# A change to a kernel

A Trainium2 kernel in raw Bass. Each change is traced through the code before it is run; then its result is given, and at the end why.

## The inputs

From the reference program:

~~~python
kernel_name = 'mk_gnn_ffn_d1_gnn_r8_b538a9'
_drawn_inputs = setup_inputs
def setup_inputs(seed: int=0):
    np.random.seed(seed)
    _w = jnp.asarray
    def _rec_inputs():
        import jax
        import jax.numpy as jnp
        _gk = jax.random.key(seed)
        x = -6.415e-05 + 1 * jax.random.normal(jax.random.fold_in(_gk, 1), (2500, 512), jnp.float32)
        src = jax.random.randint(jax.random.fold_in(_gk, 2), (80000,), 0, 2500, jnp.int32)
        dst = jax.random.randint(jax.random.fold_in(_gk, 3), (80000,), 0, 2500, jnp.int32)
        _o = jnp.argsort(dst, stable=True)
        src = src[_o]
        dst = dst[_o]
        return (x, src, dst)
    x, src, dst = _rec_inputs()
    def _L0_gnn_setup():
        import jax, jax.numpy as jnp
        import numpy as np
        N_NODES = 2500
        key = jax.random.key(seed)
        ks = jax.random.split(key, 6)
        d = 512
        E = 80000
        x = jax.random.normal(ks[0], (N_NODES, d), dtype=jnp.float32)
        edge_index = jax.random.randint(ks[1], (2, E), 0, N_NODES, dtype=jnp.int64)
        s = 1.0 / np.sqrt(d)
        W1 = jax.random.uniform(ks[2], (d, d), jnp.float32, -s, s)
        b1 = jax.random.uniform(ks[3], (d,), jnp.float32, -s, s)
        W2 = jax.random.uniform(ks[4], (d, d), jnp.float32, -s, s)
        b2 = jax.random.uniform(ks[5], (d,), jnp.float32, -s, s)
        return {'x': x, 'edge_index': edge_index, 'W1': W1, 'b1': b1, 'W2': W2, 'b2': b2}
    _L0_gnn_all = _L0_gnn_setup()
    _L0_gnn_in = {k: v for k, v in _L0_gnn_all.items() if k in ('W1', 'b1', 'W2', 'b2')}
    del _L0_gnn_all
    def _L0_ffn_setup():
        import jax, jax.numpy as jnp
        import numpy as np
        B, L, D, H, E, K = (8, 1024, 512, 256, 8, 2)
        SCALE = 0.02
        key = jax.random.key(seed)
        ks = jax.random.split(key, 6)
        return {'x': jax.random.normal(ks[0], (B, L, D), dtype=jnp.float32), 'Wg': jax.random.normal(ks[1], (D, E), dtype=jnp.float32) * SCALE, 'W1': jax.random.normal(ks[2], (E, D, H), dtype=jnp.float32) * SCALE, 'b1': jax.random.normal(ks[3], (E, H), dtype=jnp.float32) * SCALE, 'W2': jax.random.normal(ks[4], (E, H, D), dtype=jnp.float32) * SCALE, 'b2': jax.random.normal(ks[5], (E, D), dtype=jnp.float32) * SCALE}
    _L0_ffn_all = _L0_ffn_setup()
    _L0_ffn_in = {k: v for k, v in _L0_ffn_all.items() if k in ('Wg', 'W1', 'b1', 'W2', 'b2')}
    del _L0_ffn_all
    return {'x': x, 'src': src, 'dst': dst, 'L0_gnn_W1': _L0_gnn_in['W1'], 'L0_gnn_b1': _L0_gnn_in['b1'], 'L0_gnn_W2': _L0_gnn_in['W2'], 'L0_gnn_b2': _L0_gnn_in['b2'], 'L0_ffn_Wg': _L0_ffn_in['Wg'], 'L0_ffn_W1': _L0_ffn_in['W1'], 'L0_ffn_b1': _L0_ffn_in['b1'], 'L0_ffn_W2': _L0_ffn_in['W2'], 'L0_ffn_b2': _L0_ffn_in['b2']}
def setup_inputs(seed=0):
    import zlib
    import numpy as np
    out = dict(_drawn_inputs(seed))
    spreads = {}
    factors = {'L0_gnn_b1': 8.0, 'L0_gnn_b2': 3.601, 'L0_ffn_b1': 36.336, 'L0_ffn_b2': 6.562}
    for name, (base, spread) in spreads.items():
        noise = np.random.default_rng([zlib.crc32(name.encode()), seed]).standard_normal(out[name].shape)
        drawn = base * np.exp(spread * noise) if base else spread * noise
        out[name] = jnp.asarray(drawn.astype(out[name].dtype))
    for name, factor in factors.items():
        out[name] = (out[name] * factor).astype(out[name].dtype)
    return out
~~~

## The kernel

This version passes the check below. Parts that the changes do not touch are left out, as marked.

~~~python
from contextlib import ExitStack
import concourse.bass as bass
from concourse import mybir
F32 = mybir.dt.float32
F32R = mybir.dt.float32r
F16 = mybir.dt.float16
BF16 = mybir.dt.bfloat16
I32 = mybir.dt.int32
U32 = mybir.dt.uint32
ALU = mybir.AluOpType
ACT = mybir.ActivationFunctionType
AX = mybir.AxisListType
N, D, E = 2500, 512, 80000
P = 125
T = N // P
KC = D // 128
CH = 128
NCH = E // CH
CPP = NCH // P
W = 20
NW = N // W
MW = W * T
HW = W // 2
MH = MW // 2
KS = 4
SL = 2 * KS
FULL = 255
ROWS = 640
G = 5
GN = N // G
WG = NW // G
PARTS = 5
WP = WG // PARTS
TP = T // PARTS
LOOK = 6
RING = 4
NE, H, HC = 8, 256, 2
B = 256
NB = (2 * N + NE * (B - 1)) // B
MOST = -(-N // B)
NT = 2 * (NB + 1)
FAR = -1.0e4
EPS = 1e-5
ROUND = 12582912.0
def gnn_moe(nc, x, src, dst, gW1, gb1, gW2, gb2, Wg, eW1, eb1, eW2, eb2, out):
    ctx = ExitStack()
    with ctx:
        def sem(name):
            return ctx.enter_context(nc.semaphore(name))
        def allocator(stack):
            return lambda name, shape, dt: stack.enter_context(nc.sbuf_tensor(name, shape, dt))
        edge_rows = nc.dram_tensor("edge_rows", [ROWS, 2 * CH], F32).ap()
        spans_d = nc.dram_tensor("spans_d", [2, NCH], F32).ap()
        x2_d = nc.dram_tensor("x2_d", [N, D], F32).ap()
        xt_d = nc.dram_tensor("xt_d", [N, D], F32).ap()
        y_d = nc.dram_tensor("y_d", [NB * B, D], F32).ap()
        range_d = nc.dram_tensor("range_d", [1, 2 * NW + 1], I32).ap()
        counts_d = nc.dram_tensor("counts_d", [2, 128, T, N], BF16).ap()
# ... lines 59 to 152 left out
        eb1_col = sb("eb1_col", [128, NE * HC], F32)
        eb2_sb = sb("eb2_sb", [NE, D], F32)
# ... lines 155 to 157 left out
        end_i = sb("end_i", [1, NE], I32)
# ... lines 159 to 167 left out
        before = sb("before", [P, P], F16)
# ... lines 169 to 181 left out
        dest_tile16 = sb("dest_tile16", [P, 2 * T], F16)
        dest_row = sb("dest_row", [P, 2 * T], F16)
        iota_128 = sb("iota_128", [P, 128], F16)
        iota_nt = sb("iota_nt", [P, NT], F16)
        iota_n = sb("iota_n", [P, 2, T], F16)
        iota_p = sb("iota_p", [P, 1], F32)
        iota_k = sb("iota_k", [1, NB], F32)
        at_row = sb("at_row", [P, 2 * T, 128], F16)
        at_tile = sb("at_tile", [P, 2 * T, NT], F16)
        token_part = sb("token_part", [P, 2 * T, 2, NT], F16)
# ... lines 192 to 199 left out
        xT_hi, xT_lo = (sb(n, [128, KC, B], F32R) for n in ("xT_hi", "xT_lo"))
        he = sb("he", [128, HC, B], F32)
        he_hi, he_lo = (sb(n, [128, HC, B], F32R) for n in ("he_hi", "he_lo"))
        y = sb("y", [128, 2, 2, D], F32)
        work.close()
# ... lines 205 to 207 left out
        join.close()
        ffn.close()
        psum = ctx.enter_context(nc.psum_tensor("psum", [128, 8, 512], F32))
        WIN, AGG, SM = 0, 2, 6
        names = (
            "dst_in src_in next_blank next_in x_in_a x_in_b x_in_c x_in_d w1_in w2_in small_in tables spans_ready keys_ready "
            "spans_out spans_in rows_out idx_ready gathered rows_turned rows_used stats_ready std_ready xn_ready xn_hi_ready "
            "xn_lo_ready w_split flaws_ready flaws_done range_ready range_out range_in "
            "gen_cleared gen_turned gen_taken gen_free gen_ready gen_win gen_half gen_split gen_stored gen_saved counts_in rest_in "
            "hot_ready win_done counts_ready counts_final agg_main agg_done hT_hi_ready hT_ready mlp1_done relu_ready h1_split "
            "mlp2_done x2_ready std2_ready xt_ready res_in_a res_in_b res_sum x2_out_a x2_out_b xt_turned xt_T_ready gate_done "
            "gate_taken top_ready topi_ready dve_step act_step pool_step "
            "x2_landed route_tables chosen_ready ranked slots_known spread_ready spread_done tokens_ready shifted_ready exp_ready "
            "scores_ready scores_turned scores_T_ready "
            "ew_in_a ew_in_b w_hi_ready w_lo_ready eb_in xg_in_a xg_in_b x_now_ready turned xT_hi_ready xT_ready up_done "
            "gelu_ready he_ready down_done y0_taken y1_taken y_out_a y_out_b yb_in_a yb_in_b yb_in_c yb_in_d "
            "x2_back_in bias_done bias_added summed out_a out_b out_c out_d").split()
        S = {n: sem(n) for n in names}
        block = ctx.enter_context(nc.Block())
        x_tiles = x.rearrange("(p t) d -> p t d", t=T)
        x_in_sems = [S["x_in_a"], S["x_in_b"], S["x_in_c"], S["x_in_d"]]
        res_in = [S["res_in_a"], S["res_in_b"]]
        x2_out = [S["x2_out_a"], S["x2_out_b"]]
        ew_in = [S["ew_in_a"], S["ew_in_b"]]
        xg_in = [S["xg_in_a"], S["xg_in_b"]]
# ... lines 233 to 235 left out
        def stepper(eng, s):
            count = [0]
            def step(ins):
                ins.then_inc(s, 1)
                count[0] += 1
                eng.wait_ge(s, count[0])
            return step
        def mlp1_chunks(part):
            return {0: (0, 1), 1: (2, 3)}.get(part, ())
        def mlp2_tiles(part):
            return {3: (0, 1), 4: (2, 3)}.get(part, ())
        @block.sync
        def _(sp):
# ... lines 249 to 257 left out
            for t in range(T):
                if t == 4:
# ... lines 260 to 266 left out
                    sp.wait_ge(S["spans_out"], 16)
                    sp.dma_start(spans_b[:], spans_d.rearrange("(o a) c -> o a c", o=1).broadcast_to([NW, 2, NCH])).then_inc(S["spans_in"], 16)
                if t >= 4:
                    sp.wait_ge(S["xn_ready"], t - 3)
# ... lines 271 to 286 left out
            def store(g, tiles):
                for q in tiles:
                    n = 4 * g + q
                    rows = slice(n * P, (n + 1) * P)
                    sp.wait_ge(S["xt_ready"], n + 1)
                    sp.dma_start(x2_d[rows, :], x2[:, q % 2]).then_inc(x2_out[q % 2], 16)
                    sp.dma_start(xt_d[rows, :], xt[:, q]).then_inc(x2_out[q % 2], 16)
            def group_counts(n, g):
                return counts[:, g % 2], counts_d[n, :, :, g * GN:(g + 1) * GN]
            def load_expert(e):
                if e >= 2:
                    sp.wait_ge(S["w_hi_ready"], e - 1)
                    sp.wait_ge(S["w_lo_ready"], e - 1)
                sp.dma_start(w_raw[:, e % 2, 0].rearrange("p (k h) -> p k h", k=KC),
                             eW1[e].rearrange("(k p) h -> p k h", p=128)).then_inc(ew_in[e % 2], 16)
                sp.dma_start(w_raw[:, e % 2, 1].rearrange("p (k h) -> p k h", k=HC),
                             eW2[e].rearrange("(k p) h -> p k h", p=128)).then_inc(ew_in[e % 2], 16)
            for it in range(G + 3):
# ... lines 305 to 314 left out
                if 0 <= it - 1 < G:
                    with sp.If(flag > 0):
                        sp.wait_ge(S["agg_main"], it)
                        sp.dma_start(*group_counts(1, it - 1)).then_inc(S["rest_in"], 16)
                if it < G:
                    sp.wait_ge(S["counts_ready"], WG * (it + 1))
                    with sp.If(flag > 0):
                        sp.dma_start(*group_counts(0, it)).then_inc(S["counts_in"], 16)
                        sp.wait_ge(S["counts_in"], 16 * (it + 1))
                    sp.sem_inc(S["counts_final"], 1)
            for b in range(2):
                sp.wait_ge(x2_out[b], 32 * 2 * G)
            sp.sem_inc(S["x2_landed"], 1)
            for e in range(3, NE):
                load_expert(e)
            sp.wait_ge(S["gate_done"], T)
            sp.dma_start(eb1_col[:], eb1.rearrange("e (k p) -> p (e k)", p=128), allow_slow_non_contiguous=True).then_inc(S["eb_in"], 16)
            sp.dma_start(eb2_sb[:], eb2[:, :]).then_inc(S["eb_in"], 16)
            for k in range(NB):
                if k in (0, MOST + 1, 2 * MOST + 1):
                    if k == 0:
                        sp.wait_ge(S["w_hi_ready"], NE)
                        sp.wait_ge(S["w_lo_ready"], NE)
                    for n in range(8 * (k // MOST), min(8 * (k // MOST) + 8, T), 4):
                        sp.dma_start(x2_back[:, n:n + 4], x2_d[n * P:(n + 4) * P, :].rearrange("(n p) d -> p n d", p=P))\
                          .then_inc(S["x2_back_in"], 16)
                sp.wait_ge(S["y0_taken"], k + 2)
                sp.wait_ge(S["y1_taken"], k + 2)
                sp.dma_start(y_d[k * B:(k + 1) * B, :].rearrange("(i p) d -> p i d", p=128), y[:, k % 2]).then_inc(y_out[k % 2], 16)
            for n in range(T):
# ... lines 345 to 349 left out
        def _(pool):
            step = stepper(pool, S["pool_step"])
            small = dict(allow_small_or_imprecise_dtypes=True)
            pool.memset(dst_next[:, 0], N)
            pool.memset(dst_next[:, 1], -1).then_inc(S["next_blank"], 1)
# ... lines 355 to 379 left out
            def low_parts(a, b):
                for t in range(a, b):
                    pool.wait_ge(S["xn_hi_ready"], t + 1)
                    pool.tensor_tensor(xn_lo[:, t], xn[:, t % 2], xn_hi[:, t], ALU.subtract).then_inc(S["xn_lo_ready"], 1)
# ... lines 384 to 391 left out
            for n, (hi, lo, s) in enumerate(((W1_hi, W1_lo, S["w1_in"]), (W2_hi, W2_lo, S["w2_in"]))):
                pool.wait_ge(s, 16)
                step(pool.tensor_copy(hi[:], W_raw[:]))
                pool.tensor_tensor(lo[:], W_raw[:], hi[:].bitcast(F32), ALU.subtract).then_inc(S["w_split"], 1)
            def split_low(e):
                pool.wait_ge(ew_in[e % 2], 32 * (e // 2 + 1))
                pool.wait_ge(S["w_hi_ready"], e + 1)
                pool.tensor_tensor(w1_lo[e][:], w_raw[:, e % 2, 0].rearrange("p (k h) -> p k h", k=KC), w1_hi[e][:].bitcast(F32), ALU.subtract)
                pool.tensor_tensor(w2_lo[e][:], w_raw[:, e % 2, 1].rearrange("p (k h) -> p k h", k=HC), w2_hi[e][:].bitcast(F32), ALU.subtract)\
                    .then_inc(S["w_lo_ready"], 1)
# ... lines 402 to 414 left out
            for e in range(1, 3):
                split_low(e)
            pool.wait_ge(S["x2_landed"], 1)
            pool.wait_ge(S["gate_done"], T)
            pool.iota(iota_128[:], pattern=[[1, 128]], base=0, channel_multiplier=0, **small)
            pool.iota(iota_nt[:], pattern=[[1, NT]], base=0, channel_multiplier=0, **small)
            pool.iota(iota_n[:], pattern=[[0, 2], [1, T]], base=0, channel_multiplier=0, **small)
            pool.iota(iota_p[:], pattern=[[0, 1]], base=0, channel_multiplier=1, **small)
            pool.iota(iota_k[:], pattern=[[1, NB]], base=0, channel_multiplier=0, **small)
            pool.memset(ones16[:], 1.0)
            pool.memset(before[:], 1.0)
            step(pool.memset(goes_on[:], 1.0))
            pool.affine_select(out=before[:], in_=before[:], compare_op=ALU.is_gt, fill=0.0, base=0,
                               pattern=[[1, P]], channel_multiplier=-1)
            pool.affine_select(out=goes_on[:], in_=goes_on[:], compare_op=ALU.is_gt, fill=0.0, base=0,
                               pattern=[[0, NE], [1, T]], channel_multiplier=0).then_inc(S["route_tables"], 1)
            def gather(k):
                if k >= 2:
                    pool.wait_ge(S["x_now_ready"], k - 1)
                for i in range(2):
                    pool.indirect_dma_start(out=xg[:, k % 2, i], out_offset=None, in_=xt_d[:, :],
                                            in_offset=bass.IndirectOffsetOnAxis(ap=token_i[:, 2 * k + i:2 * k + i + 1], axis=0),
                                            bounds_check=N - 1).then_inc(xg_in[k % 2], 16)
            for e in range(3, NE - 1):
                split_low(e)
            pool.wait_ge(S["tokens_ready"], 1)
            for k in range(NB + 1):
                gather(k)
                if k == 1:
                    split_low(NE - 1)
            for b in range(2):
                pool.wait_ge(y_out[b], 16 * ((NB + 1 - b) // 2))
            for n in range(T):
                if n >= 4:
                    pool.wait_ge(S["summed"], n - 3)
                for c in range(2):
                    pool.indirect_dma_start(out=y_back[:, n % 4, c], out_offset=None, in_=y_d[:, :],
                                            in_offset=bass.IndirectOffsetOnAxis(ap=dest_i[:, c * T + n:c * T + n + 1], axis=0),
                                            bounds_check=NB * B - 1).then_inc(yb_in[n % 4], 16)
        @block.scalar
        def _(act):
            step = stepper(act, S["act_step"])
            for n, (raw, s) in enumerate(((gW1, S["w1_in"]), (gW2, S["w2_in"]))):
                if n:
                    act.wait_ge(S["w_split"], 1)
                act.dma_start(W_raw[:], raw.rearrange("(k p) n -> p k n", p=128)).then_inc(s, 16)
                if n == 0:
                    act.dma_start(Wg_sb[:], Wg.rearrange("(k p) e -> p k e", p=128)).then_inc(S["small_in"], 16)
                    act.dma_start(b1_col[:], gb1.rearrange("(k p) -> p k", p=128), allow_slow_non_contiguous=True).then_inc(S["small_in"], 16)
                    act.dma_start(b2_row[:], gb2.rearrange("(o n) -> o n", o=1).broadcast_to([P, D])).then_inc(S["small_in"], 16)
                    act.wait_ge(S["tables"], 2)
                    for t in range(T):
                        act.wait_ge(S["stats_ready"], t + 1)
                        act.activation(std1[:, t:t + 1], mv1[:, t, 1:2], ACT.Sqrt, bias=eps_t[0:P, 0:1]).then_inc(S["std_ready"], 1)
                        if t >= 1:
                            act.wait_ge(S["xn_ready"], t)
                            act.activation(xn_hi[:, t - 1], xn[:, (t - 1) % 2], ACT.Copy).then_inc(S["xn_hi_ready"], 1)
                    act.wait_ge(S["xn_ready"], T)
                    act.activation(xn_hi[:, T - 1], xn[:, (T - 1) % 2], ACT.Copy).then_inc(S["xn_hi_ready"], 1)
            act.wait_ge(S["small_in"], 48)
            def load_residual(g, q):
                n = 4 * g + q
                if n >= 2:
                    act.wait_ge(S["x2_ready"], n - 1)
                act.dma_start(x_res[:, q % 2], x[n * P:(n + 1) * P, :]).then_inc(res_in[q % 2], 16)
            def std2s(g, tiles):
                for q in tiles:
                    act.wait_ge(S["x2_ready"], 4 * g + q + 1)
                    act.activation(ln2[:, q % 2, 8:9], ln2[:, q % 2, 7:8], ACT.Sqrt, bias=eps_t[0:P, 0:1])\
                       .then_inc(S["std2_ready"], 1)
                    if q < 2:
                        load_residual(g, q + 2)
            def gate_rows(g, tiles):
                for q in tiles:
                    n = 4 * g + q
                    act.wait_ge(S["xt_turned"], n + 1)
                    if q == 0 and g + 1 < G:
                        act.wait_ge(S["h1_split"], 4 * (g + 2))
                    if q >= 2:
                        act.wait_ge(S["gate_done"], n - 1)
                    act.activation(h1[:, q % 2], psum[:, SM + q % 2, 0:KC * P], ACT.Copy).then_inc(S["xt_T_ready"], 1)
            def split_high(e):
                act.wait_ge(ew_in[e % 2], 32 * (e // 2 + 1))
                act.activation(w1_hi[e][:], w_raw[:, e % 2, 0].rearrange("p (k h) -> p k h", k=KC), ACT.Copy)
                act.activation(w2_hi[e][:], w_raw[:, e % 2, 1].rearrange("p (k h) -> p k h", k=HC), ACT.Copy).then_inc(S["w_hi_ready"], 1)
            for it in range(G + 3):
                g = it - 2
                for part in range(PARTS):
                    if 0 <= g < G and part == 0:
# ... lines 504 to 506 left out
                        for c in range(KC):
                            if c == 0 and g >= 1:
                                act.wait_ge(S["mlp1_done"], 4 * g)
                            act.activation(hT_hi[:, c], psum[:, AGG + c, 0:GN], ACT.Copy).then_inc(S["hT_hi_ready"], 1)
                    if part == 0 and 0 <= g - 1 < G:
                        std2s(g - 1, (2, 3))
# ... lines 513 to 518 left out
                    for j in range(WP):
                        if it < G:
# ... lines 521 to 525 left out
                            act.activation(counts[:, it % 2, :, place:place + W],
                                           psum[:, WIN + j % 2, 0:MW].rearrange("p (w h) -> p h w", w=W),
                                           ACT.Copy).then_inc(S["counts_ready"], 1)
                        if 0 <= it - 3 and (part, j) == (2, 2):
                            gate_rows(it - 3, (0, 1))
                        if 0 <= it - 3 and (part, j) == (3, 0):
                            gate_rows(it - 3, (2, 3))
                    if 0 <= g < G:
                        for m in mlp1_chunks(part):
# ... lines 535 to 537 left out
                            if m < 2 and g >= 2:
                                act.wait_ge(S["gate_done"], 4 * (g - 1))
                            if m == 0 and g >= 1:
                                act.wait_ge(S["mlp2_done"], 4 * g)
                            for half in (h1[:, m % 2], h1_hi[:, m]):
                                ins = act.activation(half, psum[:, SM + m % 2, 0:GN], ACT.Relu, bias=b1_col[:, m:m + 1])
                            ins.then_inc(S["relu_ready"], 1)
                        if part == 2:
                            load_residual(g, 0)
                            load_residual(g, 1)
            act.wait_ge(S["x2_landed"], 1)
            split_high(3)
            act.wait_ge(S["shifted_ready"], 1)
            act.activation(shifted[:], shifted[:], ACT.Exp)
            act.activation(share[:], share[:], ACT.Exp).then_inc(S["exp_ready"], 1)
            for e in range(4, NE):
                split_high(e)
            def take_block(k):
                act.wait_ge(xg_in[k % 2], 32 * (k // 2 + 1))
                if k >= 1:
                    act.wait_ge(S["turned"], 2 * k)
                act.activation(x_now[:], xg[:, k % 2], ACT.Copy).then_inc(S["x_now_ready"], 1)
            def turned_high(k):
                for i in range(2):
                    act.wait_ge(S["turned"], 2 * k + i + 1)
                    act.activation(xT_hi[:, :, i * 128:(i + 1) * 128], psum[:, i].rearrange("p (c n) -> p c n", c=KC), ACT.Copy)\
                       .then_inc(S["xT_hi_ready"], 1)
            take_block(0)
            turned_high(0)
            take_block(1)
            act.wait_ge(S["eb_in"], 32)
            act.wait_ge(S["slots_known"], 1)
            act.sem_inc(S["y1_taken"], 1)
            for k in range(NB):
                expert = act.value_load(expert_i[0:1, k:k + 1], min_val=0, max_val=NE - 1)
                for m in range(HC):
                    act.wait_ge(S["up_done"], HC * k + m + 1)
                    if k >= 1:
                        act.wait_ge(S["he_ready"], HC * (k - 1) + m + 1)
                    act.activation(he[:, m], psum[:, 2 + m, 0:B], ACT.Gelu, bias=eb1_col[:, bass.ds(expert * HC + m, 1)])\
                       .then_inc(S["gelu_ready"], 1)
                turned_high(k + 1)
                if k + 2 <= NB:
                    take_block(k + 2)
                act.wait_ge(S["down_done"], 2 * k + 2)
                if k >= 2:
                    act.wait_ge(y_out[k % 2], 16 * (k // 2))
                act.activation(y[:, k % 2, 1], psum[:, 5], ACT.Copy).then_inc(S["y1_taken"], 1)
        @block.vector
        def _(dve):
            step = stepper(dve, S["dve_step"])
            key_part, lo_part = edge_rows_sb[:, :, 0], edge_rows_sb[:, :, 1]
            dve.wait_ge(S["dst_in"], 16)
            dst_v = dst_i[:].rearrange("p (c e) -> p c e", c=CPP)
            src_v = src_i[:].rearrange("p (c e) -> p c e", c=CPP)
            dve.tensor_reduce(spans[:, 0], dst_v, AX.X, ALU.min)
            dve.tensor_reduce(spans[:, 1], dst_v, AX.X, ALU.max).then_inc(S["spans_ready"], 1)
            dve.wait_ge(S["src_in"], 16)
            step(dve.tensor_scalar(lo_part, src_v, 1.0 / T, 0.5 / T - 0.5, ALU.mult, ALU.add))
            step(dve.tensor_scalar(lo_part, lo_part, ROUND, ROUND, ALU.add, ALU.subtract))
            step(dve.scalar_tensor_tensor(edge_a[:], lo_part, -float(T), src_v, ALU.mult, ALU.add))
            dve.scalar_tensor_tensor(key_part, dst_v, float(T), edge_a[:], ALU.mult, ALU.add).then_inc(S["keys_ready"], 1)
            def normalise(t):
                dve.wait_ge(x_in_sems[t % 4], 16 * (t // 4 + 1))
                step(dve.bn_stats(stat1[:, t], x_in[:, t % 4]))
                dve.bn_aggr(mv1[:, t], stat1[:, t]).then_inc(S["stats_ready"], 1)
            def normalise_end(t):
                dve.wait_ge(S["std_ready"], t + 1)
                step(dve.reciprocal(rstd1[:, t:t + 1], std1[:, t:t + 1]))
                if t >= 2:
                    dve.wait_ge(S["xn_lo_ready"], t - 1)
                ins = dve.tensor_scalar(xn[:, t % 2], x_in[:, t % 4], mv1[:, t, 0:1], rstd1[:, t:t + 1],
                                        ALU.subtract, ALU.mult)
                ins.then_inc(S["xn_ready"], 1)
# ... lines 612 to 637 left out
            def take_rows(k):
                at = 256 * (k % 2)
                dve.tensor_tensor(key_w[:, :, k], psum[:, AGG + k // 2, at:at + NW], win_base[:, k // KS], ALU.subtract)
                dve.tensor_copy(lo_w[:, :, k], psum[:, AGG + k // 2, at + 128:at + 128 + NW]).then_inc(S["rows_used"], 1)
# ... lines 642 to 653 left out
            dve.wait_ge(S["flaws_done"], 1)
            dve.tensor_scalar(flag_i[:], psum[0:1, SM, 0:1], 1.0, None, ALU.min).then_inc(S["range_ready"], 2)
            dve.wait_ge(S["range_in"], 16)
            flag = dve.value_load(range_row[0:1, 2 * NW:], min_val=0, max_val=1)
# ... lines 658 to 686 left out
            def one_hots(w):
                if w >= RING:
                    dve.wait_ge(S["win_done"], w - RING + 1)
                for hot, iota, value, width in ((hot_key, iota_key, key_w, MH), (hot_lo, iota_lo, lo_w, 128)):
                    ins = dve.tensor_tensor(hot[:, w % RING],
                                            iota[:].rearrange("p (a n) k -> p a n k", a=1).broadcast_to([128, 2, width, KS]),
                                            value[:, w].rearrange("p (a n k) -> p a n k", a=2, n=1)
                                            .broadcast_to([128, 2, width, KS]), ALU.is_equal)
                ins.then_inc(S["hot_ready"], 1)
            def split_sums(g):
                if g == 0:
                    dve.wait_ge(S["w_split"], 2)
                for c in range(KC):
                    dve.wait_ge(S["hT_hi_ready"], 4 * g + c + 1)
                    dve.tensor_tensor(hT_lo[:, c], psum[:, AGG + c, 0:GN], hT_hi[:, c].bitcast(F32), ALU.subtract)\
                       .then_inc(S["hT_ready"], 1)
            def residual(g, q):
                n = 4 * g + q
                dve.wait_ge(S["mlp2_done"], n + 1)
                dve.wait_ge(S["res_sum"], n + 1)
                if n >= 2:
                    dve.wait_ge(x2_out[q % 2], 32 * (2 * g + q // 2))
                step(dve.tensor_tensor(x2[:, q % 2], psum[0:P, SM + q % 2, :], x_res[:, q % 2], ALU.add))
                step(dve.bn_stats(ln2[:, q % 2, 0:6], x2[:, q % 2]))
                dve.bn_aggr(ln2[:, q % 2, 6:8], ln2[:, q % 2, 0:6]).then_inc(S["x2_ready"], 1)
            def residual_end(g, q):
                n = 4 * g + q
                dve.wait_ge(S["std2_ready"], n + 1)
                if g >= 1:
                    dve.wait_ge(S["xt_turned"], n - 3)
                step(dve.reciprocal(ln2[:, q % 2, 9:10], ln2[:, q % 2, 8:9]))
                dve.tensor_scalar(xt[:, q], x2[:, q % 2], ln2[:, q % 2, 6:7], ln2[:, q % 2, 9:10],
                                  ALU.subtract, ALU.mult).then_inc(S["xt_ready"], 1)
            def gate_take(g, tiles):
                for q in tiles:
                    n = 4 * g + q
                    dve.wait_ge(S["gate_done"], n + 1)
                    dve.tensor_copy(logits[:, n], psum[0:P, SM + q % 2, 0:NE]).then_inc(S["gate_taken"], 1)
                for q in tiles:
# ... lines 726 to 756 left out
            def over(ap, shape):
                return ap.broadcast_to(shape)
            dve.wait_ge(S["x2_landed"], 1)
            dve.wait_ge(S["topi_ready"], T)
            step(dve.tensor_copy(topf[:], topi[:, :, 0:2].rearrange("p n c -> p c n")))
# ... lines 762 to 765 left out
            step(ins)
            dve.tensor_tensor(either[:], chosen[:, 0], chosen[:, 1], ALU.add).then_inc(S["chosen_ready"], 1)
            dve.tensor_tensor(shifted[:], logits[:], top[:, :, 0:1].broadcast_to([P, T, NE]), ALU.subtract)
            dve.tensor_tensor(share[:], top[:, :, 0:2].rearrange("p n c -> p c n"),
                              top[:, :, 0:1].rearrange("p n o -> p o n").broadcast_to([P, 2, T]), ALU.subtract)\
               .then_inc(S["shifted_ready"], 1)
            dve.wait_ge(S["ranked"], 1)
            step(dve.tensor_copy(tile_count[:], psum[0:P, 1, 0:T * NE].rearrange("p (n e) -> p e n", e=NE)))
            dve.wait_ge(S["route_tables"], 1)
            step(dve.tensor_tensor_scan(count_up[:].rearrange("p e n -> p (e n)"), goes_on[:].rearrange("p e n -> p (e n)"),
                                        tile_count[:].rearrange("p e n -> p (e n)"), 0.0, ALU.mult, ALU.add))
            dve.tensor_tensor(slot_of[:], count_up[:], tile_count[:], ALU.subtract)
            step(dve.tensor_scalar(blocks[:], count_up[:, :, T - 1], 1.0 / B, (B - 1.0) / B - 0.5 + 0.5 / B, ALU.mult, ALU.add))
            step(dve.tensor_scalar(blocks[:], blocks[:], ROUND, ROUND, ALU.add, ALU.subtract))
            step(dve.tensor_scalar(blocks[:], blocks[:], 1.0, None, ALU.max))
            step(dve.tensor_tensor_scan(block_end[:], ones[:].broadcast_to([P, NE]), blocks[:], 0.0, ALU.mult, ALU.add))
            step(dve.tensor_tensor(block_base[:], block_end[:], blocks[:], ALU.subtract))
            step(dve.tensor_tensor(slot_of[:], slot_of[:], psum[0:P, 0, 0:T * NE].rearrange("p (n e) -> p e n", e=NE), ALU.add))
            step(dve.scalar_tensor_tensor(slot_of[:], block_base[:].rearrange("p (e o) -> p e o", o=1).broadcast_to([P, NE, T]),
                                          float(B), slot_of[:], ALU.mult, ALU.add))
            for c in range(2):
                ins = dve.tensor_tensor(picked[:, c], chosen[:, c], slot_of[:].rearrange("p e n -> p n e"), ALU.mult)
            step(ins)
            step(dve.tensor_reduce(dest[:], picked[:].rearrange("p c n e -> p (c n) e"), AX.X, ALU.add))
            step(dve.tensor_scalar(dest_tile[:], dest[:], 1.0 / 128, -0.5 + 0.5 / 128, ALU.mult, ALU.add))
            step(dve.tensor_scalar(dest_tile[:], dest_tile[:], ROUND, ROUND, ALU.add, ALU.subtract))
            dve.tensor_copy(dest_tile16[:], dest_tile[:])
            step(dve.scalar_tensor_tensor(dest_row[:], dest_tile[:], -128.0, dest[:], ALU.mult, ALU.add))
            step(dve.tensor_tensor(at_tile[:], iota_nt[:].rearrange("p (o s) -> p o s", o=1).broadcast_to([P, 2 * T, NT]),
                                   dest_tile16[:].rearrange("p (n o) -> p n o", o=1).broadcast_to([P, 2 * T, NT]), ALU.is_equal))
            dve.tensor_scalar(token_part[:, :, 0], at_tile[:], iota_p[:], None, ALU.mult)
            dve.tensor_tensor(token_part[:, :, 1], at_tile[:],
                              iota_n[:].rearrange("p c (n o) -> p (c n) o", o=1).broadcast_to([P, 2 * T, NT]), ALU.mult)
            dve.tensor_tensor(at_row[:], iota_128[:].rearrange("p (o s) -> p o s", o=1).broadcast_to([P, 2 * T, 128]),
                              dest_row[:].rearrange("p (n o) -> p n o", o=1).broadcast_to([P, 2 * T, 128]), ALU.is_equal)\
               .then_inc(S["spread_ready"], 1)
            step(dve.tensor_tensor(ends_before[:], block_end[0:1].rearrange("p (o e) -> p o e", o=1).broadcast_to([1, NB, NE]),
                                   iota_k[:].rearrange("p (k o) -> p k o", o=1).broadcast_to([1, NB, NE]), ALU.is_le))
            step(dve.tensor_reduce(expert_f[:], ends_before[:], AX.X, ALU.add))
            dve.tensor_scalar(expert_i[:], expert_f[:], float(NE - 1), None, ALU.min)
            dve.tensor_copy(end_i[:], block_end[0:1]).then_inc(S["slots_known"], 1)
            dve.wait_ge(S["spread_done"], 1)
            step(dve.tensor_copy(dest_i[:], dest[:]))
            step(dve.tensor_copy(token_low[:], psum[:, 2, 0:NT]))
            dve.scalar_tensor_tensor(token_i[:], psum[:, 2, NT:2 * NT], float(P), token_low[:], ALU.mult, ALU.add)\
               .then_inc(S["tokens_ready"], 1)
            dve.wait_ge(S["exp_ready"], 1)
            step(dve.tensor_reduce(total[:], shifted[:], AX.X, ALU.add))
            step(dve.reciprocal(total[:], total[:]))
            step(dve.tensor_tensor(share[:], share[:], total[:].rearrange("p (o n) -> p o n", o=1).broadcast_to([P, 2, T]), ALU.mult))
            step(dve.tensor_tensor(share_sum[:], share[:, 0], share[:, 1], ALU.add))
            step(dve.tensor_scalar(share_sum[:], share_sum[:], 1e-6, None, ALU.add))
            step(dve.reciprocal(share_sum[:], share_sum[:]))
            step(dve.tensor_tensor(share[:], share[:], share_sum[:].rearrange("p (o n) -> p o n", o=1).broadcast_to([P, 2, T]), ALU.mult))
            for c in range(2):
                ins = dve.tensor_tensor(chosen[:, c], chosen[:, c], share[:, c].rearrange("p (n o) -> p n o", o=1).broadcast_to([P, T, NE]),
                                        ALU.mult)
            step(ins)
            dve.tensor_tensor(scores[:], chosen[:, 0], chosen[:, 1], ALU.add).then_inc(S["scores_ready"], 1)
# ... lines 825 to 828 left out
            def turned_low(k):
                for i in range(2):
                    dve.wait_ge(S["xT_hi_ready"], 2 * k + i + 1)
                    part = slice(i * 128, (i + 1) * 128)
                    dve.tensor_tensor(xT_lo[:, :, part], psum[:, i].rearrange("p (c n) -> p c n", c=KC),
                                      xT_hi[:, :, part].bitcast(F32), ALU.subtract).then_inc(S["xT_ready"], 1)
            turned_low(0)
            dve.sem_inc(S["y0_taken"], 1)
            for k in range(NB):
                for m in range(HC):
                    dve.wait_ge(S["gelu_ready"], HC * k + m + 1)
                    if k >= 1:
                        dve.wait_ge(S["down_done"], 2 * k)
                    step(dve.tensor_copy(he_hi[:, m], he[:, m]))
                    dve.tensor_tensor(he_lo[:, m], he[:, m], he_hi[:, m].bitcast(F32), ALU.subtract).then_inc(S["he_ready"], 1)
                turned_low(k + 1)
                dve.wait_ge(S["down_done"], 2 * k + 1)
                if k >= 2:
                    dve.wait_ge(y_out[k % 2], 16 * (k // 2))
                dve.tensor_copy(y[:, k % 2, 0], psum[:, 4]).then_inc(S["y0_taken"], 1)
            def add_bias(n):
                dve.wait_ge(S["bias_done"], n + 1)
                dve.tensor_tensor(x2_back[:, n], x2_back[:, n], psum[0:P, 1 + n % 4, :], ALU.add).then_inc(S["bias_added"], 1)
# ... lines 852 to 864 left out
        def _(pe):
# ... lines 866 to 873 left out
            pe.wait_ge(S["flaws_ready"], 1)
            mm(psum[0:1, SM, 0:1], flaw[:, 0:1], ones[:], start=True, stop=True).then_inc(S["flaws_done"], 1)
            pe.wait_ge(S["range_in"], 16)
            flag = pe.value_load(range_row[0:1, 2 * NW:], min_val=0, max_val=1)
# ... lines 878 to 898 left out
            def window(w, j):
                free = {0: w, 1: w - 1}.get(j, w - 1)
                if free > 0:
                    pe.wait_ge(S["counts_ready"], free)
                pe.wait_ge(S["hot_ready"], w + 1)
                for a in range(2):
                    half = psum[:, WIN + j % 2, a * MH:(a + 1) * MH]
                    mm(half, self_row[:, 127 - w:255 - w], self_cols[:, a * MH:(a + 1) * MH], start=True, stop=False)
                    for k in range(KS):
                        ins = mm(half, hot_lo[:, w % RING, a, :, k], hot_key[:, w % RING, a, :, k], start=False, stop=(k == KS - 1))
                ins.then_inc(S["win_done"], 1)
            def sums(g, part):
# ... lines 911 to 922 left out
                if part == PARTS - 1:
# ... lines 924 to 931 left out
                    mm(psum[0:127, AGG + KC - 1, 0:MW], self_row[:, 128:255], self_cols[:], start=False, stop=True,
                       skip_group_check=True).then_inc(S["agg_done"], 1)
            def mlp1(g, m):
                if m == 0:
# ... lines 936 to 976 left out
            def gate(g, tiles):
                for q in tiles:
                    n = 4 * g + q
                    pe.wait_ge(S["xt_T_ready"], n + 1)
                    for c in range(KC):
                        ins = mm(psum[0:P, SM + q % 2, 0:NE], h1[:, q % 2, c * P:(c + 1) * P], Wg_sb[:, c],
                                 start=(c == 0), stop=(c == KC - 1))
                    ins.then_inc(S["gate_done"], 1)
            pe.wait_ge(S["small_in"], 48)
            for it in range(G + 3):
                for part in range(PARTS):
# ... lines 988 to 999 left out
                    if 0 <= it - 2 < G:
                        for m in mlp1_chunks(part):
                            mlp1(it - 2, m)
                        for q in mlp2_tiles(part):
                            mlp2(it - 2, q)
                    if 0 <= it - 3 and part == 2:
                        gate(it - 3, (0, 1))
            pe.wait_ge(S["chosen_ready"], 1)
            pe.wait_ge(S["route_tables"], 1)
            choices = either[:].rearrange("p n e -> p (n e)")
            mm(psum[0:P, 0, 0:T * NE], before[:], choices, start=True, stop=True)
            mm(psum[0:P, 1, 0:T * NE], ones16[:], choices, start=True, stop=True).then_inc(S["ranked"], 1)
            pe.wait_ge(S["spread_ready"], 1)
            for n in range(2 * T):
                ins = mm(psum[:, 2, 0:2 * NT], at_row[:, n], token_part[:, n].rearrange("p a s -> p (a s)"),
                         start=(n == 0), stop=(n == 2 * T - 1))
            ins.then_inc(S["spread_done"], 1)
            def turn(k):
                pe.wait_ge(S["x_now_ready"], k + 1)
                for i in range(2):
                    for c in range(KC):
                        ins = pe.transpose(psum[:, i, c * 128:(c + 1) * 128], x_now[:, i, c * 128:(c + 1) * 128], ident[:])
                    ins.then_inc(S["turned"], 1)
            pe.wait_ge(S["scores_ready"], 1)
            for n in range(T):
                ins = pe.transpose(psum[0:NE, 3 + n // 4, n % 4 * P:(n % 4 + 1) * P], scores[:, n], ident[0:P, 0:P])
                if n % 4 == 3:
                    ins.then_inc(S["scores_turned"], 1)
            turn(0)
            pe.wait_ge(S["scores_T_ready"], T // 4)
            pe.wait_ge(S["tokens_ready"], 1)
            pe.wait_ge(S["slots_known"], 1)
            start = 0
            for e in range(NE):
                end = NB if e == NE - 1 else pe.value_load(end_i[0:1, e:e + 1], min_val=1, max_val=NB)
                pe.wait_ge(S["w_lo_ready"], e + 1)
                with pe.Fori(start, end) as k:
                    pe.wait_ge(S["xT_ready"], k * 2 + 2)
                    trio = [(w1_hi, xT_hi), (w1_lo, xT_hi), (w1_hi, xT_lo)]
                    for m in range(HC):
                        cols = slice(m * 128, (m + 1) * 128)
                        for c in range(KC):
                            for i, (w_, x_) in enumerate(trio):
                                ins = mm(psum[:, 2 + m, 0:B], w_[e][:, c, cols], x_[:, c], start=(c == 0 and i == 0),
                                         stop=(c == KC - 1 and i == 2))
                        ins.then_inc(S["up_done"], 1)
                    turn(k + 1)
                    trio = [(he_hi, w2_hi), (he_hi, w2_lo), (he_lo, w2_hi)]
                    for m in range(HC):
                        pe.wait_ge(S["he_ready"], k * 2 + (m + 1))
                        for i in range(2):
                            if m == 0:
                                pe.wait_ge((S["y0_taken"], S["y1_taken"])[i], k + 1)
                            for n, (h_, w_) in enumerate(trio):
                                ins = mm(psum[:, 4 + i, :], h_[:, m, i * 128:(i + 1) * 128], w_[e][:, m],
                                         start=(m == 0 and n == 0), stop=(m == HC - 1 and n == 2))
                            if m == HC - 1:
                                ins.then_inc(S["down_done"], 1)
                start = end
            pe.wait_ge(S["eb_in"], 32)
            pe.wait_ge(S["y0_taken"], NB + 1)
            pe.wait_ge(S["y1_taken"], NB + 1)
            for n in range(T):
                if n >= 4:
                    pe.wait_ge(S["bias_added"], n - 3)
                mm(psum[0:P, 1 + n % 4, :], scores_T[:, n], eb2_sb[:], start=True, stop=True).then_inc(S["bias_done"], 1)
_INS = ["x", "src", "dst", "L0_gnn_W1", "L0_gnn_b1", "L0_gnn_W2", "L0_gnn_b2",
        "L0_ffn_Wg", "L0_ffn_W1", "L0_ffn_b1", "L0_ffn_W2", "L0_ffn_b2"]
def kernel(**inputs):
    import numpy as _np
    import concourse.bacc as _bacc
    from concourse.bass_utils import run_bass_kernel_spmd as _run
    nc = _bacc.Bacc("TRN2", target_bir_lowering=False, num_devices=1)
    arrays, args = {}, []
    for name in _INS:
        a = _np.ascontiguousarray(inputs[name])
        arrays[f"in_{name}"] = a
        args.append(nc.dram_tensor(f"in_{name}", a.shape, mybir.dt.from_np(a.dtype), kind="ExternalInput").ap())
    args.append(nc.dram_tensor("out_x", (N, D), F32, kind="ExternalOutput").ap())
# ... lines 1079 to 1082 left out
~~~

## The check

Each version is built for the chip and then run in the instruction-level simulator with its race detector on. The run must end, and the outputs must be finite and agree with the reference within bounds. A version can fail by a data race, a semaphore race, a deadlock, NaN or inf, wrong values, a read of memory that it has not written, or a refusal by the build. The simulator fills memory that was never written with NaN and refuses most reads of bytes that still belong to an earlier tile.

## Change 1, to the kernel above

~~~diff
--- before.py
+++ after.py
@@ -38,6 +38,7 @@
 B = 256
 NB = (2 * N + NE * (B - 1)) // B
 MOST = -(-N // B)
+SPREAD = 8
 NT = 2 * (NB + 1)
 FAR = -1.0e4
 EPS = 1e-5
@@ -217,7 +218,7 @@
             "hot_ready win_done counts_ready counts_final agg_main agg_done hT_hi_ready hT_ready mlp1_done relu_ready h1_split "
             "mlp2_done x2_ready std2_ready xt_ready res_in_a res_in_b res_sum x2_out_a x2_out_b xt_turned xt_T_ready gate_done "
             "gate_taken top_ready topi_ready dve_step act_step pool_step "
-            "x2_landed route_tables chosen_ready ranked slots_known spread_ready spread_done tokens_ready shifted_ready exp_ready "
+            "x2_landed route_tables chosen_ready ranked slots_known at_tile_ready parts_ready spread_ready spread_done tokens_ready shifted_ready exp_ready "
             "scores_ready scores_turned scores_T_ready "
             "ew_in_a ew_in_b w_hi_ready w_lo_ready eb_in xg_in_a xg_in_b x_now_ready turned xT_hi_ready xT_ready up_done "
             "gelu_ready he_ready down_done y0_taken y1_taken y_out_a y_out_b yb_in_a yb_in_b yb_in_c yb_in_d "
@@ -326,10 +327,11 @@
                 sp.wait_ge(x2_out[b], 32 * 2 * G)
             sp.sem_inc(S["x2_landed"], 1)
             for e in range(3, NE):
+                if e == 4:
+                    sp.wait_ge(S["gate_done"], T)
+                    sp.dma_start(eb1_col[:], eb1.rearrange("e (k p) -> p (e k)", p=128), allow_slow_non_contiguous=True).then_inc(S["eb_in"], 16)
+                    sp.dma_start(eb2_sb[:], eb2[:, :]).then_inc(S["eb_in"], 16)
                 load_expert(e)
-            sp.wait_ge(S["gate_done"], T)
-            sp.dma_start(eb1_col[:], eb1.rearrange("e (k p) -> p (e k)", p=128), allow_slow_non_contiguous=True).then_inc(S["eb_in"], 16)
-            sp.dma_start(eb2_sb[:], eb2[:, :]).then_inc(S["eb_in"], 16)
             for k in range(NB):
                 if k in (0, MOST + 1, 2 * MOST + 1):
                     if k == 0:
@@ -435,13 +437,16 @@
                     pool.indirect_dma_start(out=xg[:, k % 2, i], out_offset=None, in_=xt_d[:, :],
                                             in_offset=bass.IndirectOffsetOnAxis(ap=token_i[:, 2 * k + i:2 * k + i + 1], axis=0),
                                             bounds_check=N - 1).then_inc(xg_in[k % 2], 16)
-            for e in range(3, NE - 1):
-                split_low(e)
+            split_low(3)
+            pool.wait_ge(S["at_tile_ready"], 1)
+            pool.tensor_tensor(token_part[:, :, 1], at_tile[:],
+                               iota_n[:].rearrange("p c (n o) -> p (c n) o", o=1).broadcast_to([P, 2 * T, NT]), ALU.mult)\
+                .then_inc(S["parts_ready"], 1)
             pool.wait_ge(S["tokens_ready"], 1)
             for k in range(NB + 1):
                 gather(k)
-                if k == 1:
-                    split_low(NE - 1)
+                if 1 <= k < NE - 3:
+                    split_low(k + 3)
             for b in range(2):
                 pool.wait_ge(y_out[b], 16 * ((NB + 1 - b) // 2))
             for n in range(T):
@@ -454,6 +459,7 @@
         @block.scalar
         def _(act):
             step = stepper(act, S["act_step"])
+            act.wait_ge(S["stats_ready"], 1)
             for n, (raw, s) in enumerate(((gW1, S["w1_in"]), (gW2, S["w2_in"]))):
                 if n:
                     act.wait_ge(S["w_split"], 1)
@@ -550,8 +556,9 @@
             act.wait_ge(S["shifted_ready"], 1)
             act.activation(shifted[:], shifted[:], ACT.Exp)
             act.activation(share[:], share[:], ACT.Exp).then_inc(S["exp_ready"], 1)
-            for e in range(4, NE):
-                split_high(e)
+            act.wait_ge(S["at_tile_ready"], 1)
+            act.activation(token_part[:, :, 0], at_tile[:], ACT.Copy, scale=iota_p[:]).then_inc(S["parts_ready"], 1)
+            split_high(4)
             def take_block(k):
                 act.wait_ge(xg_in[k % 2], 32 * (k // 2 + 1))
                 if k >= 1:
@@ -579,6 +586,8 @@
                 turned_high(k + 1)
                 if k + 2 <= NB:
                     take_block(k + 2)
+                if k + 5 < NE:
+                    split_high(k + 5)
                 act.wait_ge(S["down_done"], 2 * k + 2)
                 if k >= 2:
                     act.wait_ge(y_out[k % 2], 16 * (k // 2))
@@ -791,14 +800,13 @@
             step(dve.tensor_scalar(dest_tile[:], dest_tile[:], ROUND, ROUND, ALU.add, ALU.subtract))
             dve.tensor_copy(dest_tile16[:], dest_tile[:])
             step(dve.scalar_tensor_tensor(dest_row[:], dest_tile[:], -128.0, dest[:], ALU.mult, ALU.add))
-            step(dve.tensor_tensor(at_tile[:], iota_nt[:].rearrange("p (o s) -> p o s", o=1).broadcast_to([P, 2 * T, NT]),
-                                   dest_tile16[:].rearrange("p (n o) -> p n o", o=1).broadcast_to([P, 2 * T, NT]), ALU.is_equal))
-            dve.tensor_scalar(token_part[:, :, 0], at_tile[:], iota_p[:], None, ALU.mult)
-            dve.tensor_tensor(token_part[:, :, 1], at_tile[:],
-                              iota_n[:].rearrange("p c (n o) -> p (c n) o", o=1).broadcast_to([P, 2 * T, NT]), ALU.mult)
-            dve.tensor_tensor(at_row[:], iota_128[:].rearrange("p (o s) -> p o s", o=1).broadcast_to([P, 2 * T, 128]),
-                              dest_row[:].rearrange("p (n o) -> p n o", o=1).broadcast_to([P, 2 * T, 128]), ALU.is_equal)\
-               .then_inc(S["spread_ready"], 1)
+            (dve.tensor_tensor(at_tile[:], iota_nt[:].rearrange("p (o s) -> p o s", o=1).broadcast_to([P, 2 * T, NT]),
+                                   dest_tile16[:].rearrange("p (n o) -> p n o", o=1).broadcast_to([P, 2 * T, NT]), ALU.is_equal)
+                 .then_inc(S["at_tile_ready"], 1))
+            for n in range(0, 2 * T, SPREAD):
+                dve.tensor_tensor(at_row[:, n:n + SPREAD], iota_128[:].rearrange("p (o s) -> p o s", o=1).broadcast_to([P, SPREAD, 128]),
+                                  dest_row[:, n:n + SPREAD].rearrange("p (n o) -> p n o", o=1).broadcast_to([P, SPREAD, 128]),
+                                  ALU.is_equal).then_inc(S["spread_ready"], 1)
             step(dve.tensor_tensor(ends_before[:], block_end[0:1].rearrange("p (o e) -> p o e", o=1).broadcast_to([1, NB, NE]),
                                    iota_k[:].rearrange("p (k o) -> p k o", o=1).broadcast_to([1, NB, NE]), ALU.is_le))
             step(dve.tensor_reduce(expert_f[:], ends_before[:], AX.X, ALU.add))
@@ -1009,8 +1017,10 @@
             choices = either[:].rearrange("p n e -> p (n e)")
             mm(psum[0:P, 0, 0:T * NE], before[:], choices, start=True, stop=True)
             mm(psum[0:P, 1, 0:T * NE], ones16[:], choices, start=True, stop=True).then_inc(S["ranked"], 1)
-            pe.wait_ge(S["spread_ready"], 1)
+            pe.wait_ge(S["parts_ready"], 2)
             for n in range(2 * T):
+                if n % SPREAD == 0:
+                    pe.wait_ge(S["spread_ready"], n // SPREAD + 1)
                 ins = mm(psum[:, 2, 0:2 * NT], at_row[:, n], token_part[:, n].rearrange("p a s -> p (a s)"),
                          start=(n == 0), stop=(n == 2 * T - 1))
             ins.then_inc(S["spread_done"], 1)
@@ -1031,7 +1041,7 @@
             pe.wait_ge(S["slots_known"], 1)
             start = 0
             for e in range(NE):
-                end = NB if e == NE - 1 else pe.value_load(end_i[0:1, e:e + 1], min_val=1, max_val=NB)
+                end = pe.value_load(end_i[0:1, e:e + 1], min_val=1, max_val=NB)
                 pe.wait_ge(S["w_lo_ready"], e + 1)
                 with pe.Fori(start, end) as k:
                     pe.wait_ge(S["xT_ready"], k * 2 + 2)
@@ -1056,6 +1066,16 @@
                             if m == HC - 1:
                                 ins.then_inc(S["down_done"], 1)
                 start = end
+            with pe.If(start < NB):
+                with pe.Fori(start, NB) as k:
+                    pe.wait_ge(S["xT_ready"], k * 2 + 2)
+                    pe.sem_inc(S["up_done"], HC)
+                    pe.wait_ge(S["x_now_ready"], k + 2)
+                    pe.sem_inc(S["turned"], 2)
+                    pe.wait_ge(S["he_ready"], k * 2 + HC)
+                    for i in range(2):
+                        pe.wait_ge((S["y0_taken"], S["y1_taken"])[i], k + 1)
+                    pe.sem_inc(S["down_done"], 2)
             pe.wait_ge(S["eb_in"], 32)
             pe.wait_ge(S["y0_taken"], NB + 1)
             pe.wait_ge(S["y1_taken"], NB + 1)
~~~

### Trace

1. The hunks, in order.
 - `SPREAD = 8`: a constant.
 - Semaphore names: adds `at_tile_ready` and `parts_ready`.
 - SP: the `gate_done` wait and the `eb1_col`/`eb2_sb` loads move before `load_expert(4)`.
 - Pool: `split_low(4..6)` leaves the stretch before `tokens_ready`. Pool now writes `token_part[:, :, 1]`. `split_low(k + 3)` follows `gather(k)` for k = 1..4.
 - ACT start: `wait_ge(stats_ready, 1)`.
 - ACT route: ACT writes `token_part[:, :, 0]`; only `split_high(4)` stays before the blocks.
 - ACT block loop: `split_high(k + 5)` for k = 0, 1, 2.
 - DVE: `at_tile` signals `at_tile_ready`; `at_row` is written in 5 pieces of 8 with `spread_ready` each.
 - PE spread: waits `parts_ready` 2, then `spread_ready` 1..5.
 - PE experts: the last `end` comes from `end_i`, and an `If`/`Fori` tail covers the unused blocks by `sem_inc`.

2. ACT start. ACT has no hidden lines there. Its first work formerly issued DMAs, waited `tables`, and then waited `stats_ready` 1. Could DVE need one of those DMAs before `normalise(0)`? Its printed waits are `dst_in`, `src_in` and `x_in_a`, and ACT issues none of these. Lines 642 to 653, which call `normalise`, are left out; nothing printed puts a weight before the statistics.

3. SP and `eb`. The removed order gave the loads `w_hi_ready` 6 and `w_lo_ready` 6 as well, through `load_expert(7)`. The loads keep `x2_landed` (SP's own increment) and `gate_done` = 20. Could their bytes still be in use by the graph phase? The allocations around `eb1_col` are partly left out. Pool begins the routing tables after exactly `x2_landed` and `gate_done`, so that pair is the printed end of the graph phase. For a cycle: `gate_done` comes from PE gates fed by ACT's graph loop, all before ACT's `x2_landed` wait, so it needs no expert above 2. ACT still waits `eb_in` 32 before its first Gelu, and PE before the bias.

4. `token_part`. DVE writes `at_tile` and increments `at_tile_ready` on that instruction's completion. ACT reads it with `scale=iota_p[:]`, a [125, 1] fp32 pointer; the Trainium skill allows the scale of an ACTIVATE to be a per-partition pointer. `iota_p` is Pool's, before `route_tables`, which DVE awaited before `at_tile`, so ACT inherits the order. Pool reads `iota_n`, its own earlier write, after a wait on DVE that followed `route_tables`; the increment sits on Pool's last table instruction. All operands are SBUF. The halves 0 and 1 of axis 2 are disjoint bytes. Values are at most 124 in fp16, hence exact.

5. Can `parts_ready` 2 be met early? There are exactly two increments, one from each engine, so either order requires both. `at_row`: n = 0, 8, 16, 24, 32 covers 40 rows, with `spread_ready` 1..5. PE at n = 0 waits 1, at n = 16 waits 3, at n = 39 it has waited 5. `dest_row` was stepped before, and the dropped step on `at_tile` has no later DVE reader. `spread_done` follows all reads.

6. Weight schedule, as a deadlock question.
 - Load 4 needs both counts at 3, load 5 at 4, load 6 at 5, load 7 at 6.
 - Before the blocks: ACT splits 3 and 4; Pool splits low 3. So load 5 can go.
 - Pool: gather 0, gather 1, low 4 (needs `w_hi` 5, done), gather 2 (needs `x_now_ready` 1), low 5 (needs `w_hi` 6), gather 3, low 6, gather 4, low 7.
 - ACT k = 0: `take_block(2)` needs gather 2, which precedes low 5; then `split_high(5)` raises `w_hi` to 6. Low 5 follows.
 - ACT k = 1: `take_block(3)` needs gather 3, after low 5, already released; then `split_high(6)`, whose load needs `w_lo` 5.
 - ACT k = 2: `take_block(4)` needs gather 4, after low 6, whose `w_hi` 7 came at k = 1; then `split_high(7)`, whose load needs `w_hi` 6 and `w_lo` 6.
 - ACT k = 3: `take_block(5)` needs gather 5, after low 7, released at k = 2.

7. SP stores no y until `w_hi_ready` and `w_lo_ready` are 8. ACT and DVE first wait `y_out[0]` at k = 2. Is there a cycle? ACT does `split_high(7)` before that wait. DVE does `turned_low(3)` before its own. ACT at k = 2 needs `turned` from PE's block 2, which needs `xT_ready` 6 from DVE's k = 1. None needs a store. Each expert has at least one block (`blocks` is maxed with 1), so block k uses an expert of at most k. Blocks 0..3 need low 0..3, finished before gathering. Blocks 4..7 need low 4..7, released in the order of step 6 by ACT k at most 2. The schedule closes.

8. Raw slots: `ew_in[1]` is 96 only after 1, 3 and 5, since load 7 awaits `w_hi` 6. The same reasoning gives 6 on the even slot. `w_raw` slots are overwritten only after both splits.

9. The last `end`. NB = (5000 + 2040) // 256 = 27. The sum of the ceilings is at most 27, and an empty expert counted as 1 keeps the bound: (5000 + 7·255 + 256) / 256 is below 28. `end_i` is copied over all 8 experts before `slots_known`. Thus `max_val=NB` holds.

10. Tail, say s real blocks. The real block s − 1 issued `turn(s)`. At k = s PE waits `xT_ready` 2s + 2. A sequencer increment does not wait for earlier engine work, so could `sem_inc(up_done)` overtake the matmul's? `xT_ready` 2s + 2 comes from DVE iteration s − 1, after `he_ready`, Gelu and hence `up_done` 2s. So the up matmuls are complete. The same value implies `turned` 2s + 2, so `turned` then goes cleanly to 2s + 4.

11. `down_done`: `y0_taken` and `y1_taken` at s + 1 mean both copies of block s − 1 ended, each after its `down_done` wait, up to 2s. The increment by 2 follows. All three counters are raised only by PE. DVE waits 2k + 1 and ACT waits 2k + 2; a jump from 2k to 2k + 2 satisfies both, with banks 4 and 5 separate.

12. Tail data. ACT's `turned_high(k + 1)` reads banks 0 and 1 after `turned` 2k + 3; DVE's reads for block k ended by the `xT_ready` wait, so no bank collision arises. `x_now` is rewritten only after `turned`, and no PE transpose reads it in the tail. Banks 2 to 5 hold the last real block, so the Gelu and y copies read written, finite bytes. The stale y goes to rows from 256·s on; `dest_i` names only real slots.

13. Tail liveness, first, middle and last: `x_now_ready` k + 2 comes from ACT's k − 1 (or its preamble); at k = 26 it is 28, reached by `take_block(27)` at ACT k = 25. `he_ready` 2k + 2 follows the raised `up_done`. The final `turned` is 56, which `turned_high(27)` needs. When s = 27 the `If` skips the tail. PE then waits `y0_taken` and `y1_taken` at 28 before bias banks 1 to 4, and these still follow the last reads of those banks.

14. `x2_back` waits: at k = 11, y of blocks 0..10 is taken, and any real matmul among them has completed through `down_done`; dummy blocks read no weights. The later `w_lo_ready` 8 only delays the first loads and the y stores behind them. Nothing earlier is released.

15. Weighing. No fault follows from the printed lines. The riskiest new access is the tail's counter raising in place of matmul completions; `pe.wait_ge(S["xT_ready"], k * 2 + 2)` and the `y0_taken`/`y1_taken` waits close it. The remaining doubt lies in the left-out allocation around `eb1_col` and in the builder's acceptance of the `If` around `Fori` on PE. The forecast is a pass.

Verdict before the run: it passes the check (chance of passing: 85 in 100).

### Result

The version passed the check.

## Why change 1 passed

A near version deadlocked:

~~~text
DeadlockException: Deadlock detected!
simulate(): machine quiescent with 14 timeline(s) still parked — deadlock:
  Core 0: ACT waits for SP, SP waits for ACT.
  The program has branches, so an instruction said to be still to come may never run.
  Core 0: ACT is stuck at I-1641 (EventSemaphore, just before kernel.py:578): eb_in (Sem192) is 0 and must be >= 32. SP I-310 (DMACopy, kernel.py:332) would add 16, but comes 3 instructions after I-306, where SP is stuck; 1 more instruction would add to it.
  Core 0: SP is stuck at I-306 (EventSemaphore, just before kernel.p
~~~

From that version to this one:

~~~diff
--- before.py
+++ after.py
@@ -328,8 +328,9 @@
             sp.sem_inc(S["x2_landed"], 1)
             for e in range(3, NE):
+                if e == 4:
+                    sp.wait_ge(S["gate_done"], T)
+                    sp.dma_start(eb1_col[:], eb1.rearrange("e (k p) -> p (e k)", p=128), allow_slow_non_contiguous=True).then_inc(S["eb_in"], 16)
+                    sp.dma_start(eb2_sb[:], eb2[:, :]).then_inc(S["eb_in"], 16)
                 load_expert(e)
-            sp.wait_ge(S["gate_done"], T)
-            sp.dma_start(eb1_col[:], eb1.rearrange("e (k p) -> p (e k)", p=128), allow_slow_non_contiguous=True).then_inc(S["eb_in"], 16)
-            sp.dma_start(eb2_sb[:], eb2[:, :]).then_inc(S["eb_in"], 16)
             for k in range(NB):
                 if k in (0, MOST + 1, 2 * MOST + 1):
~~~

The easiest place to break is the moved weight splitting. Of the old `for e in range(4, NE)` the change leaves only `split_high(4)` before ACT's block loop and puts `split_high(k + 5)` inside it, behind `act.wait_ge(S["eb_in"], 32)`. `load_expert(7)` waits for `w_hi_ready` 6, and the sixth increment is `split_high(5)`, now inside that loop.

The near version kept both `eb_in` loads after the whole `load_expert` loop. SP could not pass `load_expert(7)` until ACT ran `split_high(5)`, while ACT waited for loads that SP had yet to issue. The message shows this: ACT stuck with `eb_in` at 0 needing 32, SP stuck at I-306, ahead of I-310, which would add 16. The text naming SP's semaphore is cut off; the code makes it likely the `w_hi_ready` 6 wait.

This version issues both loads at `if e == 4:`, after `load_expert(3)`, which needs only counts of 2. What remains in front is `x2_landed` and `gate_done` = T, neither of which needs a later expert. In the kernel before the change, `for e in range(4, NE): split_high(e)` ran before the `eb_in` wait, so the old place of the loads was safe.

The deciding rule comes from the code: one queue runs in order, so an increment must not stand behind a wait that depends on it.

The trace in hindsight. The forecast was right. Step 3 decided it: it noted that the old order put `w_hi_ready` 6 in front of the loads, that ACT waits `eb_in` before its first Gelu, and that `gate_done` needs no expert above 2. With step 6's order of splits this rules out the cycle that the near version ran into, though no step says that `split_high(5)` now stands behind `eb_in`, and step 15 ranked the PE tail as the riskiest place instead. Steps 2 and 3 rested partly on left-out lines (the `normalise` calls, the allocations around `eb1_col`); the passing run settles both for the simulator. It also settles the `If` around `Fori` for the build. The chip is not run.

To carry over. When weight splits move behind a wait in one engine's loop, check that the loads feeding that wait do not stand, on their issuing queue, behind a wait for those same splits.
